# Re-pipelined tile schedule: split, whole-product and turned buffers re-laid out, right-hand loads merged, all five engine programs reordered

A Trainium2 kernel in raw Bass, reviewed for correctness before it was run.

## The reference

~~~python
import numpy as np
import jax
import jax.numpy as jnp
def _softmax(x, axis=-1):
    return jax.nn.softmax(x, axis=axis)
def _gelu(x):
    return jax.nn.gelu(x, approximate=True)
def _silu(x):
    return jax.nn.silu(x)
def _sigmoid(x):
    return jax.nn.sigmoid(x)
def _layernorm(x, axis=-1, eps=1e-05):
    m = jnp.mean(x, axis=axis, keepdims=True)
    v = jnp.var(x, axis=axis, keepdims=True)
    return (x - m) / jnp.sqrt(v + eps)
def _scatter_add(tgt, idx, src, axis=0):
    return tgt.at[idx].add(src)
def _segment_sum(src, seg, n):
    return jax.ops.segment_sum(src, seg, n)
kernel_name = 'mk_rec_standalone_d1_rec_r8_120f6f'
def setup_inputs(seed: int=0):
    np.random.seed(seed)
    _w = jnp.asarray
    def _rec_inputs():
        import jax
        import jax.numpy as jnp
        _rk = jax.random.key(seed)
        r_x = -0.000611745 + 1.00059 * jax.random.normal(jax.random.fold_in(_rk, 1), (2048, 39, 16), jnp.float32)
        return r_x
    r_x = _rec_inputs()
    def _L0_rec_setup():
        import jax, jax.numpy as jnp
        import numpy as np
        key = jax.random.key(seed)
        k1, k2, k3 = jax.random.split(key, 3)
        B, M, D = (512, 39, 16)
        H = [128, 128]
        x = jax.random.normal(k1, (B, M, D), dtype=jnp.float32)
        W0 = jax.random.normal(k2, (1, M * M, H[0]), dtype=jnp.float32) * 0.05
        W1 = jax.random.normal(k3, (1, M * H[0], H[1]), dtype=jnp.float32) * 0.05
        return {'x': x, 'W0': W0, 'W1': W1}
    _L0_rec_all = _L0_rec_setup()
    _L0_rec_in = {k: v for k, v in _L0_rec_all.items() if k in ('W0', 'W1')}
    del _L0_rec_all
    return {'r_x': r_x, 'L0_rec_W0': _L0_rec_in['W0'], 'L0_rec_W1': _L0_rec_in['W1']}
def reference(r_x, L0_rec_W0, L0_rec_W1):
    import jax
    import jax.numpy as jnp
    def _L0_rec_ref(x, W0, W1):
        import jax, jax.numpy as jnp
        import numpy as np
        m = x.shape[1]
        x0 = x
        xk = x
        outs = []
        for W in (W0, W1):
            Hk = xk.shape[1]
            Hn = W.shape[-1]
            Wr = W.reshape(m, Hk, Hn)
            xk = jnp.einsum('bid,bjd,ijh->bhd', x0, xk, Wr)
            outs.append(xk)
        result = jnp.concatenate(outs, axis=1)
        return jnp.sum(result, axis=-1)
    y = _L0_rec_ref(r_x, L0_rec_W0, L0_rec_W1)
    return y
_drawn_inputs = setup_inputs
def setup_inputs(seed=0):
    import zlib
    import numpy as np
    out = dict(_drawn_inputs(seed))
    spreads = {}
    factors = {}
    for name, (base, spread) in spreads.items():
        noise = np.random.default_rng([zlib.crc32(name.encode()), seed]).standard_normal(out[name].shape)
        drawn = base * np.exp(spread * noise) if base else spread * noise
        out[name] = jnp.asarray(drawn.astype(out[name].dtype))
    for name, factor in factors.items():
        out[name] = (out[name] * factor).astype(out[name].dtype)
    return out
~~~

## The kernel before

This version passed the check below.

~~~python
from contextlib import ExitStack
import numpy as np
import concourse.bass as bass
from concourse import mybir
F32 = mybir.dt.float32
F32R = mybir.dt.float32r
ALU = mybir.AluOpType
COPY = mybir.ActivationFunctionType.Copy
SQUARE = mybir.ActivationFunctionType.Square
P = 128
B, M, D = 2048, 39, 16
H = 128
GC = 512
NG = B * D // GC
TILES = 7
FULL = TILES - 1
LEFT = range(18, 30)
LEFT_HI, LEFT_HI2, LEFT_LO = 0, M, 2 * M
NQ = GC // P
BQ = P // D
MI = M + 1
CB = 8
NB = CB * GC // D
NCH = NG // CB
LO_ROW = 64
LO_AT = 2 * M
REP = (0, 2, 4)
LOADED = (1, 3, 5)
WHOLE = (1, 3)
SPLIT = (0, 2, 4, 5)
POOL_PROD = (1, 3)
DVE_PROD = (0, 2, 4, 5)
POOL_LOW = (2, 5)
DVE_LOW = (0, 4, FULL)
HIGHS = (*SPLIT, FULL)
ORDER = (*HIGHS, *WHOLE)
MAINS = [0, 1, 2, 3, None, 4, 5, FULL]
NW = 4
PIECES = -(-M // NW)
STEPS = len(MAINS)
SLOT = {0: 0, 2: 1, "turn": 2, 4: 3}
FILL_AT = {1: ("turn", 0), 2: (4, 0), 5: (0, 1), 7: (2, 1)}
RING = 4
G_AT = {4: (0, 1), 5: (2,), 6: (3,)}
XSB = 4
PPG = 2
def pair_slots():
    left = set(LEFT)
    cap = [FULL * len(range(v, P, M)) for v in range(M)]
    own = {(i, i): i for i in range(M) if i not in left}
    for i in range(M):
        for s in range(1, (M + 1) // 2):
            j = (i + s) % M
            own[min(i, j), max(i, j)] = i
    count = [0] * M
    for v in own.values():
        count[v] += 1
    for v in range(M):
        while count[v] < cap[v]:
            back, queue, found = {v: None}, [v], None
            while queue and found is None:
                a = queue.pop(0)
                for u in range(M):
                    if u not in back and own[min(u, a), max(u, a)] == u:
                        back[u] = a
                        queue.append(u)
                        if count[u] > cap[u]:
                            found = u
                            break
            u = found
            while back[u] is not None:
                a = back[u]
                own[min(u, a), max(u, a)] = a
                u = a
            count[found] -= 1
            count[v] += 1
    assert count == cap
    free = {v: [(t, m) for t in range(FULL) for m in range(v, P, M)] for v in range(M)}
    slots = [(*free[v].pop(), v, i + j - v) for (i, j), v in sorted(own.items())]
    for i in LEFT:
        slots += [(FULL, r + i, i, i) for r in (LEFT_HI, LEFT_HI2, LEFT_LO)]
    return slots
def build(nc, xa, xb, xd, w0a, w0b, w1, sel, ident, out):
    with ExitStack() as ctx:
        def sb(name, shape, dt=F32):
            return ctx.enter_context(nc.sbuf_tensor(name, shape, dt))
        def sem(name):
            return ctx.enter_context(nc.semaphore(name))
        w0h = sb("w0h", [P, len(HIGHS), H], F32R)
        w0l = sb("w0l", [P, len(HIGHS), H], F32R)
        w0w = sb("w0w", [P, len(WHOLE), H])
        selr = sb("selr", [P, len(REP), P], F32R)
        w1h = sb("w1h", [P, M, H], F32R)
        w1l = sb("w1l", [P, M, H], F32R)
        gh = sb("gh", [P, MI, NB], F32R)
        gl = sb("gl", [P, MI, NB], F32R)
        xs = sb("xs", [P, XSB, GC])
        xhl = sb("xhl", [P, 2, GC], F32R)
        xr = sb("xr", [P, len(LOADED), GC])
        f = sb("f", [P, RING, GC])
        fh = sb("fh", [P, RING, GC], F32R)
        fl = sb("fl", [P, RING, GC], F32R)
        x1 = sb("x1", [P, 2, GC])
        x1th = sb("x1th", [P, 2, NQ, H], F32R)
        x1tl = sb("x1tl", [P, 2, NQ, H], F32R)
        xdr = sb("xdr", [P, 2, NQ, MI])
        xdhl = sb("xdhl", [P, 2, NQ, 2, MI], F32R)
        xbd = sb("xbd", [P, 2, NQ, 2, BQ, MI], F32R)
        outs = sb("outs", [P, 2, NB])
        idn = sb("idn", [P, P])
        ring = ctx.enter_context(nc.psum_tensor("ring", [P, RING, GC], F32))
        acc = ctx.enter_context(nc.psum_tensor("acc", [P, 2, GC], F32))
        pg = ctx.enter_context(nc.psum_tensor("pg", [P, 2, GC], F32))
        f_flat = f[:, :, :].rearrange("p s c -> p (s c)")
        x1_flat = x1[:, :, :].rearrange("p s c -> p (s c)")
        sel_raw = f_flat[:, 0:len(REP) * P]
        w0a_raw = f_flat[:, 2 * GC:2 * GC + TILES * H]
        w0b_raw = x1_flat[:, 0:TILES * H]
        consts_in = sem("consts_in")
        ident_in = sem("ident_in")
        sel_ready = sem("sel_ready")
        w0_sum = sem("w0_sum")
        w0_high = sem("w0_high")
        w0_ready = sem("w0_ready")
        xbd_zero = sem("xbd_zero")
        w1_in = sem("w1_in")
        w1_high = sem("w1_high")
        w1_ready = sem("w1_ready")
        xs_in = [sem(f"xs_in{n}") for n in range(XSB)]
        x_high = sem("x_high")
        x_low = sem("x_low")
        xr_in = [sem(f"xr_in{n}") for n in range(len(LOADED))]
        xd_in = [sem("xd_in0"), sem("xd_in1")]
        xd_high = sem("xd_high")
        xd_low = sem("xd_low")
        xbd_in = [sem("xbd_in0"), sem("xbd_in1")]
        rep_done = sem("rep_done")
        prod_dve = sem("prod_dve")
        prod_pool = sem("prod_pool")
        high_done = sem("high_done")
        low_dve = sem("low_dve")
        low_pool = sem("low_pool")
        main_done = sem("main_done")
        x1_ready = sem("x1_ready")
        turned = sem("turned")
        x1t_high = sem("x1t_high")
        x1t_low = sem("x1t_low")
        g_done = sem("g_done")
        g_high = sem("g_high")
        g_low = sem("g_low")
        fin_done = sem("fin_done")
        out1_ready = sem("out1_ready")
        out2_ready = sem("out2_ready")
        outs_dma = sem("outs_dma")
        def tile_n(g, t):
            return TILES * g + t + 1
        def nth_of(tiles, g, t):
            return len(tiles) * g + tiles.index(t) + 1
        def nth(j, gi, bufs):
            return CB // bufs * j + gi // bufs + 1
        def wait_product(eng, g, t):
            if t in POOL_PROD:
                eng.wait_ge(prod_pool, nth_of(POOL_PROD, g, t))
            else:
                eng.wait_ge(prod_dve, nth_of(DVE_PROD, g, t))
        def wait_high(eng, g, t):
            eng.wait_ge(high_done, nth_of(HIGHS, g, t))
        def wait_low(eng, g, t):
            if t in POOL_LOW:
                eng.wait_ge(low_pool, nth_of(POOL_LOW, g, t))
            else:
                eng.wait_ge(low_dve, nth_of(DVE_LOW, g, t))
        def wait_f_free(eng, g, gi, t, first):
            if not (first and gi == 0 and t < RING):
                dg, dt = before(gi, t, RING)
                if dt in WHOLE:
                    eng.wait_ge(main_done, tile_n(g + dg, dt))
                else:
                    wait_high(eng, g + dg, dt)
                    wait_low(eng, g + dg, dt)
        def buf(gi, t):
            return (TILES * gi + t) % RING
        def before(gi, t, back):
            n = t - back
            return (0, n) if n >= 0 else (-1, n + TILES)
        def g_at(gi, q):
            b0 = ((gi - 1) % CB) * (NB // CB) + q * BQ
            return slice(b0, b0 + BQ)
        def g_psum(q):
            return pg[:, q % 2, 0:BQ * MI].rearrange("p (b i) -> p i b", b=BQ)
        block = ctx.enter_context(nc.Block())
        @block.sync
        def _(sp):
            def load_x(j, gi):
                sp.dma_start(xs[:, gi % XSB, :], xa[CB * j + gi]).then_inc(xs_in[gi % XSB], 16)
            def load_right(g, n):
                sp.dma_start(xr[:, n, :], xb[g, n]).then_inc(xr_in[n], 16)
            def load_xd(j, gi):
                sp.dma_start(xdr[:, gi % 2, :, :], xd[CB * j + gi]).then_inc(xd_in[gi % 2], 16)
            def w1_load(p):
                n = min(NW, M - NW * p)
                if p:
                    sp.wait_ge(w1_ready, p)
                sp.dma_start(outs[:, :, :].rearrange("p a b -> p (a b)")[:, 0:n * H],
                             w1[:, NW * p * H:(NW * p + n) * H])\
                  .then_inc(w1_in if p < PIECES - 1 else outs_dma, 16)
            def blocks(g, gi, first):
                sp.wait_ge(xd_low, g + 1)
                if first:
                    sp.wait_ge(xbd_zero, 1)
                s = gi % 2
                for b in range(BQ):
                    rows = slice(D * b, D * b + D)
                    sp.dma_start(xbd[rows, s, :, :, b, :].rearrange("p q s i -> p (q s) i").bitcast(F32),
                                 xdhl[rows, s, :, :, :].rearrange("p q s i -> p (q s) i").bitcast(F32))\
                      .then_inc(xbd_in[s], 16)
            def send(c):
                sp.wait_ge(out1_ready, c + 1)
                sp.wait_ge(out2_ready, c + 1)
                sp.dma_start(out[c], outs[:, :, :]).then_inc(outs_dma, 16)
            def chunk(j, first, last):
                for gi in range(CB):
                    g = CB * j + gi
                    if not (last and gi == CB - 1):
                        for n in (0, 1):
                            wait_product(sp, g, LOADED[n])
                            load_right(g + 1, n)
                    if not (first and gi == 0):
                        sp.wait_ge(main_done, TILES * g)
                    if not (last and gi + XSB - 1 >= CB):
                        load_x(j, gi + XSB - 1)
                    blocks(g, gi, first and gi < 2)
                    if not (last and gi + 2 >= CB):
                        load_xd(j, gi + 2)
                    if not (last and gi == CB - 1):
                        wait_product(sp, g, LOADED[2])
                        load_right(g + 1, 2)
                    if gi == 2 and not first:
                        send(j - 1)
                    if first:
                        for p in range(PPG * gi + 1, min(PPG * (gi + 1) + 1, PIECES)):
                            w1_load(p)
            load_x(0, 0)
            sp.dma_start(sel_raw, sel).then_inc(consts_in, 16)
            sp.dma_start(w0a_raw, w0a).then_inc(consts_in, 16)
            sp.dma_start(w0b_raw, w0b).then_inc(consts_in, 16)
            for n in range(len(LOADED)):
                load_right(0, n)
            load_xd(0, 0)
            load_xd(0, 1)
            sp.dma_start(idn[:, :], ident).then_inc(ident_in, 16)
            load_x(0, 1)
            load_x(0, 2)
            w1_load(0)
            chunk(0, True, False)
            with sp.Fori(1, NCH - 1) as j:
                chunk(j, False, False)
            chunk(NCH - 1, False, True)
            send(NCH - 1)
            sp.wait_ge(outs_dma, 16 * (NCH + 1))
        @block.tensor
        def _(pe):
            def fill_rep(g, gi, t, first):
                if not (first and gi == 0):
                    wait_product(pe, g - 1, t)
                if t == 0:
                    pe.wait_ge(x_low, g + 1)
                nc.tensor.matmul(ring[:, SLOT[t], :], selr[:, REP.index(t), :], xhl[:, gi % 2, :],
                                 start=True, stop=True).then_inc(rep_done, 1)
            def fill_turn(g, gi, fresh):
                pe.wait_ge(x1_ready, g + 1)
                if not fresh:
                    pe.wait_ge(x1t_low, g)
                for q in range(NQ):
                    last = nc.tensor.transpose(ring[:, SLOT["turn"], q * H:(q + 1) * H],
                                               x1[:, gi % 2, q * P:(q + 1) * P], idn[:, :])
                last.then_inc(turned, 1)
            def main(g, gi, t, fresh):
                if t == 0 and not fresh:
                    pe.wait_ge(x1_ready, g - 1)
                s, o = buf(gi, t), acc[:, gi % 2, :]
                if t in WHOLE:
                    wait_product(pe, g, t)
                    nc.tensor.matmul(o, w0w[:, WHOLE.index(t), :], f[:, s, :], start=False, stop=False)\
                      .then_inc(main_done, 1)
                    return
                wait_high(pe, g, t)
                wait_low(pe, g, t)
                wh, wl = w0h[:, HIGHS.index(t), :], w0l[:, HIGHS.index(t), :]
                if t < FULL:
                    nc.tensor.matmul(o, wh, fh[:, s, :], start=t == 0, stop=False)
                    nc.tensor.matmul(o, wl, fh[:, s, :], start=False, stop=False)
                    nc.tensor.matmul(o, wh, fl[:, s, :], start=False, stop=False).then_inc(main_done, 1)
                else:
                    nc.tensor.matmul(o, wl, fh[:, s, :], start=False, stop=True).then_inc(main_done, 1)
            def g_tile(j, g, gi, q, fresh, after_final):
                s = gi % 2
                if q == 0:
                    pe.wait_ge(x1t_low, g + 1)
                    pe.wait_ge(xbd_in[s], 16 * BQ * nth(j, gi, 2))
                    if after_final is not None:
                        pe.wait_ge(out2_ready, after_final)
                if not (fresh and q < 2):
                    pe.wait_ge(g_low, NQ * g + q - 1)
                o = pg[:, q % 2, 0:BQ * MI]
                xh = xbd[:, s, q, 0, :, :].rearrange("p b i -> p (b i)")
                xl = xbd[:, s, q, 1, :, :].rearrange("p b i -> p (b i)")
                nc.tensor.matmul(o, x1th[:, s, q, :], xh, start=True, stop=False)
                nc.tensor.matmul(o, x1th[:, s, q, :], xl, start=False, stop=False)
                nc.tensor.matmul(o, x1tl[:, s, q, :], xh, start=False, stop=True).then_inc(g_done, 1)
            def final(c):
                pe.wait_ge(g_low, CB * NQ * (c + 1))
                pe.wait_ge(w1_ready, PIECES)
                o = pg[:, 0, 0:NB]
                for i in range(M):
                    nc.tensor.matmul(o, w1h[:, i, :], gh[:, i, :], start=i == 0, stop=False)
                    nc.tensor.matmul(o, w1l[:, i, :], gh[:, i, :], start=False, stop=False)
                    last = nc.tensor.matmul(o, w1h[:, i, :], gl[:, i, :], start=False, stop=i == M - 1)
                last.then_inc(fin_done, 1)
            def chunk(j, first, last):
                for gi in range(CB):
                    g = CB * j + gi
                    for k in range(STEPS):
                        if k in FILL_AT:
                            what, ahead = FILL_AT[k]
                            if what == "turn":
                                if not (first and gi == 0):
                                    fill_turn(g - 1, gi - 1, first and gi == 1)
                            elif not (last and gi + ahead >= CB):
                                fill_rep(g + ahead, gi + ahead, what, first)
                        if MAINS[k] is not None:
                            main(g, gi, MAINS[k], first and gi < 2)
                        if not (first and gi == 0):
                            for q in G_AT.get(k, ()):
                                g_tile(j, g - 1, gi - 1, q, first and gi == 1,
                                       j if gi == 1 and not first else None)
                        if k == 0 and gi == 1 and not first:
                            final(j - 1)
            pe.wait_ge(sel_ready, 1)
            fill_rep(0, 0, 0, True)
            fill_rep(0, 0, 2, True)
            pe.wait_ge(w0_ready, 3)
            pe.wait_ge(ident_in, 16)
            chunk(0, True, False)
            with pe.Fori(1, NCH - 1) as j:
                chunk(j, False, False)
            chunk(NCH - 1, False, True)
            fill_turn(NG - 1, CB - 1, False)
            for q in range(NQ):
                g_tile(NCH - 1, NG - 1, CB - 1, q, False, None)
            final(NCH - 1)
        @block.scalar
        def _(act):
            def high(g, gi, t, first):
                s = buf(gi, t)
                if not (first and gi == 0 and t < RING):
                    dg, dt = before(gi, t, RING)
                    act.wait_ge(main_done, tile_n(g + dg, dt))
                if t < FULL:
                    wait_product(act, g, t)
                    nc.scalar.activation(fh[:, s, :], f[:, s, :], COPY).then_inc(high_done, 1)
                else:
                    wait_f_free(act, g, gi, t, first)
                    nc.scalar.activation(f[96:P, s, :], xs[96:P, gi % XSB, :], SQUARE)
                    nc.scalar.activation(fh[:, s, :], xs[:, gi % XSB, :], SQUARE).then_inc(high_done, 1)
            def x1_out(g, gi):
                act.wait_ge(main_done, tile_n(g, FULL))
                nc.scalar.activation(x1[:, gi % 2, :], acc[:, gi % 2, :], COPY).then_inc(x1_ready, 1)
            def x_split(j, gi, first):
                g = CB * j + gi
                act.wait_ge(xs_in[gi % XSB], 16 * nth(j, gi, XSB))
                if not first:
                    act.wait_ge(rep_done, len(REP) * (g - 1))
                nc.scalar.activation(xhl[:, gi % 2, :], xs[:, gi % XSB, :], COPY).then_inc(x_high, 1)
            def xd_split(j, gi, first):
                g = CB * j + gi
                act.wait_ge(xd_in[gi % 2], 16 * nth(j, gi, 2))
                if not first:
                    act.wait_ge(xbd_in[gi % 2], 16 * BQ * (nth(j, gi, 2) - 1))
                nc.scalar.activation(xdhl[:, gi % 2, :, 0, :], xdr[:, gi % 2, :, :], COPY).then_inc(xd_high, 1)
            def turned_high(g, gi):
                act.wait_ge(turned, g + 1)
                nc.scalar.activation(x1th[:, gi % 2, :, :],
                                     ring[:, SLOT["turn"], :].rearrange("p (q h) -> p q h", h=H), COPY)\
                  .then_inc(x1t_high, 1)
            def g_high_part(g, gi, q, freed):
                act.wait_ge(g_done, NQ * g + q + 1)
                if q == 0 and freed is not None:
                    act.wait_ge(fin_done, freed)
                    act.wait_ge(out1_ready, freed)
                nc.scalar.activation(gh[:, :, g_at(gi + 1, q)], g_psum(q), COPY).then_inc(g_high, 1)
            def final_out(c):
                act.wait_ge(fin_done, c + 1)
                act.wait_ge(outs_dma, 16 * (c + 1))
                nc.scalar.activation(outs[:, 1, :], pg[:, 0, 0:NB], COPY).then_inc(out2_ready, 1)
            def w1_piece(p):
                n = min(NW, M - NW * p)
                if p < PIECES - 1:
                    act.wait_ge(w1_in, 16 * (p + 1))
                else:
                    act.wait_ge(outs_dma, 16)
                nc.scalar.activation(w1h[:, NW * p:NW * p + n, :],
                                     outs[:, :, :].rearrange("p a b -> p (a b)")[:, 0:n * H], COPY)\
                  .then_inc(w1_high, 1)
            def chunk(j, first, last):
                for gi in range(CB):
                    g = CB * j + gi
                    prev = not (first and gi == 0)
                    more = not (last and gi == CB - 1)
                    piece = PPG * gi if first else PIECES
                    high(g, gi, 0, first)
                    if prev and not (first and gi == 1):
                        g_high_part(g - 2, gi - 2, 3, None)
                    if more:
                        x_split(j, gi + 1, first and gi == 0)
                    if prev:
                        x1_out(g - 1, gi - 1)
                    high(g, gi, 2, first)
                    if gi == 1 and not first:
                        final_out(j - 1)
                    if more:
                        xd_split(j, gi + 1, first and gi == 0)
                    if prev:
                        turned_high(g - 1, gi - 1)
                    if piece < PIECES:
                        w1_piece(piece)
                    high(g, gi, 4, first)
                    high(g, gi, 5, first)
                    if prev:
                        g_high_part(g - 1, gi - 1, 0, j if gi == 1 and not first else None)
                        g_high_part(g - 1, gi - 1, 1, None)
                    if piece + 1 < PIECES:
                        w1_piece(piece + 1)
                    high(g, gi, 6, first)
                    if prev:
                        g_high_part(g - 1, gi - 1, 2, None)
            x_split(0, 0, True)
            xd_split(0, 0, True)
            act.wait_ge(consts_in, 48)
            nc.scalar.activation(selr[:, :, :], sel_raw.rearrange("p (t m) -> p t m", m=P), COPY)\
              .then_inc(sel_ready, 1)
            act.wait_ge(w0_sum, 1)
            n = len(HIGHS)
            nc.scalar.activation(w0h[:, :, :], w0a_raw[:, 0:n * H].rearrange("p (t h) -> p t h", h=H), COPY)\
              .then_inc(w0_high, 1)
            nc.scalar.activation(w0l[:, n - 1, :], w0b_raw[:, (n - 1) * H:n * H], COPY).then_inc(w0_high, 1)
            chunk(0, True, False)
            with act.Fori(1, NCH - 1) as j:
                chunk(j, False, False)
            chunk(NCH - 1, False, True)
            g_high_part(NG - 2, CB - 2, 3, None)
            x1_out(NG - 1, CB - 1)
            turned_high(NG - 1, CB - 1)
            for q in range(NQ):
                g_high_part(NG - 1, CB - 1, q, None)
            final_out(NCH - 1)
        @block.vector
        def _(dve):
            def product(j, gi, t, first):
                g = CB * j + gi
                if t in REP:
                    dve.wait_ge(rep_done, nth_of(REP, g, t))
                    right = ring[:, SLOT[t], :]
                else:
                    dve.wait_ge(xr_in[LOADED.index(t)], 16 * (g + 1))
                    right = xr[:, LOADED.index(t), :]
                wait_f_free(dve, g, gi, t, first)
                nc.vector.tensor_tensor(f[:, buf(gi, t), :], right, xs[:, gi % XSB, :], ALU.mult)\
                  .then_inc(prod_dve, 1)
            def low(g, gi, t):
                s = buf(gi, t)
                wait_high(dve, g, t)
                if t < FULL:
                    nc.vector.tensor_tensor(fl[:, s, :], f[:, s, :], fh[:, s, :], ALU.subtract)\
                      .then_inc(low_dve, 1)
                else:
                    nc.vector.tensor_tensor(fh[96:P, s, :], f[96:P, s, :], fh[96:P, s, :], ALU.subtract)\
                      .then_inc(low_dve, 1)
            def turned_low(g, gi):
                dve.wait_ge(x1t_high, g + 1)
                nc.vector.tensor_tensor(x1tl[:, gi % 2, :, :],
                                        ring[:, SLOT["turn"], :].rearrange("p (q h) -> p q h", h=H),
                                        x1th[:, gi % 2, :, :], ALU.subtract).then_inc(x1t_low, 1)
            def g_low_part(g, gi, q):
                dve.wait_ge(g_high, NQ * g + q + 1)
                nc.vector.tensor_tensor(gl[:, :, g_at(gi + 1, q)], g_psum(q), gh[:, :, g_at(gi + 1, q)],
                                        ALU.subtract).then_inc(g_low, 1)
            def chunk(j, first, last):
                for gi in range(CB):
                    g = CB * j + gi
                    prev = not (first and gi == 0)
                    low(g, gi, 0)
                    if prev and not (first and gi == 1):
                        g_low_part(g - 2, gi - 2, 3)
                    product(j, gi, 2, first)
                    if prev:
                        turned_low(g - 1, gi - 1)
                    product(j, gi, 4, first)
                    low(g, gi, 4)
                    product(j, gi, 5, first)
                    if not (last and gi == CB - 1):
                        product(j, gi + 1, 0, False)
                    if prev:
                        g_low_part(g - 1, gi - 1, 0)
                        g_low_part(g - 1, gi - 1, 1)
                    low(g, gi, 6)
                    if prev:
                        g_low_part(g - 1, gi - 1, 2)
            dve.wait_ge(consts_in, 48)
            n = len(SPLIT)
            nc.vector.tensor_tensor(w0a_raw[:, 0:n * H], w0a_raw[:, 0:n * H], w0b_raw[:, 0:n * H],
                                    ALU.add).then_inc(w0_sum, 1)
            nc.vector.tensor_tensor(w0w[:, :, :],
                                    w0a_raw[:, (n + 1) * H:TILES * H].rearrange("p (t h) -> p t h", h=H),
                                    w0b_raw[:, (n + 1) * H:TILES * H].rearrange("p (t h) -> p t h", h=H),
                                    ALU.add).then_inc(w0_ready, 1)
            dve.wait_ge(w0_high, 2)
            nc.vector.tensor_tensor(w0l[:, 0:n, :], w0a_raw[:, 0:n * H].rearrange("p (t h) -> p t h", h=H),
                                    w0h[:, 0:n, :], ALU.subtract).then_inc(w0_ready, 1)
            last = w0b_raw[:, n * H:(n + 1) * H]
            nc.vector.tensor_tensor(last, last, w0l[:, n, :], ALU.subtract).then_inc(w0_sum, 1)
            dve.wait_ge(w0_sum, 2)
            nc.vector.tensor_tensor(w0l[:, n, :], last, w0h[:, n, :], ALU.add).then_inc(w0_ready, 1)
            dve.wait_ge(w0_ready, 3)
            dve.wait_ge(sel_ready, 1)
            product(0, 0, 0, True)
            chunk(0, True, False)
            with dve.Fori(1, NCH - 1) as j:
                chunk(j, False, False)
            chunk(NCH - 1, False, True)
            g_low_part(NG - 2, CB - 2, 3)
            turned_low(NG - 1, CB - 1)
            for q in range(NQ):
                g_low_part(NG - 1, CB - 1, q)
        @block.gpsimd
        def _(pool):
            def product(j, gi, t, first):
                g = CB * j + gi
                pool.wait_ge(xr_in[LOADED.index(t)], 16 * (g + 1))
                pool.wait_ge(xs_in[gi % XSB], 16 * nth(j, gi, XSB))
                wait_f_free(pool, g, gi, t, first)
                nc.gpsimd.tensor_tensor(f[:, buf(gi, t), :], xr[:, LOADED.index(t), :], xs[:, gi % XSB, :],
                                        ALU.mult).then_inc(prod_pool, 1)
            def low(g, gi, t):
                s = buf(gi, t)
                wait_high(pool, g, t)
                nc.gpsimd.tensor_tensor(fl[:, s, :], f[:, s, :], fh[:, s, :], ALU.subtract)\
                  .then_inc(low_pool, 1)
            def x_split(g, gi):
                pool.wait_ge(x_high, g + 1)
                nc.gpsimd.tensor_tensor(xhl[LO_ROW:P, gi % 2, :], xs[LO_ROW:P, gi % XSB, :],
                                        xhl[LO_ROW:P, gi % 2, :], ALU.subtract).then_inc(x_low, 1)
            def xd_split(g, gi):
                pool.wait_ge(xd_high, g + 1)
                nc.gpsimd.tensor_tensor(xdhl[:, gi % 2, :, 1, :], xdr[:, gi % 2, :, :], xdhl[:, gi % 2, :, 0, :],
                                        ALU.subtract).then_inc(xd_low, 1)
            def w1_piece(p):
                n = min(NW, M - NW * p)
                pool.wait_ge(w1_high, p + 1)
                nc.gpsimd.tensor_tensor(w1l[:, NW * p:NW * p + n, :],
                                        outs[:, :, :].rearrange("p a b -> p (a b)")[:, 0:n * H]
                                        .rearrange("p (n h) -> p n h", h=H),
                                        w1h[:, NW * p:NW * p + n, :], ALU.subtract).then_inc(w1_ready, 1)
            def first_out(c):
                pool.wait_ge(g_low, CB * NQ * (c + 1))
                pool.wait_ge(outs_dma, 16 * (c + 1))
                nc.gpsimd.tensor_tensor(outs[:, 0, :], gh[:, M, :], gl[:, M, :], ALU.add)\
                  .then_inc(out1_ready, 1)
            def chunk(j, first, last):
                for gi in range(CB):
                    g = CB * j + gi
                    more = not (last and gi == CB - 1)
                    piece = PPG * gi if first else PIECES
                    if more:
                        pool.wait_ge(prod_pool, len(POOL_PROD) * g + 1)
                        x_split(g + 1, gi + 1)
                        pool.wait_ge(x_low, g + 2)
                    product(j, gi, 3, first)
                    low(g, gi, 2)
                    if more:
                        xd_split(g + 1, gi + 1)
                    if piece < PIECES:
                        w1_piece(piece)
                    if gi == 1 and not first:
                        first_out(j - 1)
                    low(g, gi, 5)
                    if piece + 1 < PIECES:
                        w1_piece(piece + 1)
                    if more:
                        product(j, gi + 1, 1, False)
            nc.gpsimd.memset(xbd[:, :, :, :, :, :].rearrange("p u q s b i -> p (u q s b i)").bitcast(F32), 0.0)\
              .then_inc(xbd_zero, 1)
            pool.wait_ge(xbd_zero, 1)
            x_split(0, 0)
            pool.wait_ge(x_low, 1)
            xd_split(0, 0)
            pool.wait_ge(w0_ready, 3)
            pool.wait_ge(sel_ready, 1)
            product(0, 0, 1, True)
            chunk(0, True, False)
            with pool.Fori(1, NCH - 1) as j:
                chunk(j, False, False)
            chunk(NCH - 1, False, True)
            first_out(NCH - 1)
def kernel(r_x, L0_rec_W0, L0_rec_W1):
    import concourse.bacc as bacc
    from concourse.bass_utils import run_bass_kernel_spmd
    x = np.asarray(r_x)
    w0 = np.asarray(L0_rec_W0).reshape(M, M, H)
    w1 = np.asarray(L0_rec_W1).reshape(M, H, H)
    xt = x.transpose(1, 0, 2).reshape(M, NG, GC)
    xa = np.ascontiguousarray(xt[np.arange(P) % M].transpose(1, 0, 2))
    xo = np.ones((B * D, MI), x.dtype)
    xo[:, 0:M] = x.transpose(0, 2, 1).reshape(B * D, M)
    xd = np.ascontiguousarray(xo.reshape(NG, NQ, P, MI).transpose(0, 2, 1, 3))
    right = np.zeros((FULL, P), np.int64)
    w0a = np.zeros((P, TILES, H), w0.dtype)
    w0b = np.zeros((P, TILES, H), w0.dtype)
    sel = np.zeros((P, len(REP), P), np.float32)
    for t, m, i, j in pair_slots():
        if t < FULL or not LEFT_HI2 <= m < LEFT_LO:
            w0a[m, ORDER.index(t)] = w0[i, j]
        if i != j or (t == FULL and LEFT_HI2 <= m < LEFT_LO):
            w0b[m, ORDER.index(t)] = w0[j, i]
        if t < FULL:
            right[t, m] = j
        if t in REP:
            sel[j, REP.index(t), m] = 1.0
            sel[LO_AT + j, REP.index(t), m] = 1.0
    xb = np.ascontiguousarray(xt[right[list(LOADED)]].transpose(2, 0, 1, 3))
    arrays = {
        "xa": xa, "xb": xb, "xd": xd,
        "w0a": w0a.reshape(P, TILES * H), "w0b": w0b.reshape(P, TILES * H),
        "w1": np.ascontiguousarray(w1.transpose(1, 0, 2)).reshape(P, M * H),
        "sel": sel.reshape(P, len(REP) * P), "ident": np.eye(P, dtype=np.float32),
    }
    nc = bacc.Bacc("TRN2", target_bir_lowering=False, num_devices=1)
    args = [nc.dram_tensor(f"{n}_dram", a.shape, F32, kind="ExternalInput").ap() for n, a in arrays.items()]
    out = nc.dram_tensor("out_dram", (NCH, P, 2, NB), F32, kind="ExternalOutput").ap()
    build(nc, *args, out)
    r = run_bass_kernel_spmd(nc, [{f"{n}_dram": a for n, a in arrays.items()}], core_ids=[0])
    got = r.results[0]["out_dram"]
    return np.ascontiguousarray(got.transpose(0, 3, 2, 1)).reshape(B, 2 * H)
~~~

## The change

With the change each group's first tiles start one group early: products, high parts and low parts of tiles 0 and 2 and the product of tile 1 for group g+1 are made during group g, so TensorE can start a group without waiting. The four-slot ring of `f` and `fh` now holds only the five split tiles. The two whole-precision products get their own buffer `fw`, and the low parts get one slot per tile in `fl`. The space comes from keeping a single copy of `x1th` and `x1tl`. The right-hand operands of tiles 3 and 5 arrive in one DMA, and tile 1's arrives a group earlier.

~~~diff
--- before.py
+++ after.py
@@ -38,9 +38,9 @@
 NW = 4
 PIECES = -(-M // NW)
 STEPS = len(MAINS)
 SLOT = {0: 0, 2: 1, "turn": 2, 4: 3}
-FILL_AT = {1: ("turn", 0), 2: (4, 0), 5: (0, 1), 7: (2, 1)}
+FILL_AT = {1: ("turn",), 4: (0, 2), 5: (4,)}
 RING = 4
 G_AT = {4: (0, 1), 5: (2,), 6: (3,)}
 XSB = 4
 PPG = 2
@@ -98,12 +98,13 @@
         xhl = sb("xhl", [P, 2, GC], F32R)
         xr = sb("xr", [P, len(LOADED), GC])
         f = sb("f", [P, RING, GC])
         fh = sb("fh", [P, RING, GC], F32R)
-        fl = sb("fl", [P, RING, GC], F32R)
+        fl = sb("fl", [P, len(SPLIT), GC], F32R)
+        fw = sb("fw", [P, len(WHOLE), GC])
         x1 = sb("x1", [P, 2, GC])
-        x1th = sb("x1th", [P, 2, NQ, H], F32R)
-        x1tl = sb("x1tl", [P, 2, NQ, H], F32R)
+        x1th = sb("x1th", [P, NQ, H], F32R)
+        x1tl = sb("x1tl", [P, NQ, H], F32R)
         xdr = sb("xdr", [P, 2, NQ, MI])
         xdhl = sb("xdhl", [P, 2, NQ, 2, MI], F32R)
         xbd = sb("xbd", [P, 2, NQ, 2, BQ, MI], F32R)
         outs = sb("outs", [P, 2, NB])
@@ -128,9 +129,9 @@
         w1_ready = sem("w1_ready")
         xs_in = [sem(f"xs_in{n}") for n in range(XSB)]
         x_high = sem("x_high")
         x_low = sem("x_low")
-        xr_in = [sem(f"xr_in{n}") for n in range(len(LOADED))]
+        xr_in = [sem("xr_in0"), sem("xr_in1")]
         xd_in = [sem("xd_in0"), sem("xd_in1")]
         xd_high = sem("xd_high")
         xd_low = sem("xd_low")
         xbd_in = [sem("xbd_in0"), sem("xbd_in1")]
@@ -169,21 +170,22 @@
             if t in POOL_LOW:
                 eng.wait_ge(low_pool, nth_of(POOL_LOW, g, t))
             else:
                 eng.wait_ge(low_dve, nth_of(DVE_LOW, g, t))
+        def buf(gi, t):
+            return (len(HIGHS) * gi + HIGHS.index(t)) % RING
+        def before(t):
+            n = HIGHS.index(t) - RING
+            return (0, HIGHS[n]) if n >= 0 else (-1, HIGHS[n + len(HIGHS)])
         def wait_f_free(eng, g, gi, t, first):
-            if not (first and gi == 0 and t < RING):
-                dg, dt = before(gi, t, RING)
-                if dt in WHOLE:
-                    eng.wait_ge(main_done, tile_n(g + dg, dt))
-                else:
-                    wait_high(eng, g + dg, dt)
-                    wait_low(eng, g + dg, dt)
-        def buf(gi, t):
-            return (TILES * gi + t) % RING
-        def before(gi, t, back):
-            n = t - back
-            return (0, n) if n >= 0 else (-1, n + TILES)
+            if t in WHOLE:
+                if not (first and gi == 0):
+                    eng.wait_ge(main_done, tile_n(g - 1, t))
+                return
+            dg, dt = before(t)
+            if not (first and gi == 0 and dg < 0):
+                wait_high(eng, g + dg, dt)
+                wait_low(eng, g + dg, dt)
         def g_at(gi, q):
             b0 = ((gi - 1) % CB) * (NB // CB) + q * BQ
             return slice(b0, b0 + BQ)
         def g_psum(q):
@@ -192,10 +194,11 @@
         @block.sync
         def _(sp):
             def load_x(j, gi):
                 sp.dma_start(xs[:, gi % XSB, :], xa[CB * j + gi]).then_inc(xs_in[gi % XSB], 16)
-            def load_right(g, n):
-                sp.dma_start(xr[:, n, :], xb[g, n]).then_inc(xr_in[n], 16)
+            def load_right(g, first_slot, slots):
+                to = slice(first_slot, first_slot + slots)
+                sp.dma_start(xr[:, to, :], xb[g, :, to, :]).then_inc(xr_in[first_slot], 16)
             def load_xd(j, gi):
                 sp.dma_start(xdr[:, gi % 2, :, :], xd[CB * j + gi]).then_inc(xd_in[gi % 2], 16)
             def w1_load(p):
                 n = min(NW, M - NW * p)
@@ -220,22 +223,21 @@
                 sp.dma_start(out[c], outs[:, :, :]).then_inc(outs_dma, 16)
             def chunk(j, first, last):
                 for gi in range(CB):
                     g = CB * j + gi
-                    if not (last and gi == CB - 1):
-                        for n in (0, 1):
-                            wait_product(sp, g, LOADED[n])
-                            load_right(g + 1, n)
                     if not (first and gi == 0):
                         sp.wait_ge(main_done, TILES * g)
                     if not (last and gi + XSB - 1 >= CB):
                         load_x(j, gi + XSB - 1)
+                    if not (last and gi == CB - 1):
+                        wait_product(sp, g, LOADED[1])
+                        wait_product(sp, g, LOADED[2])
+                        load_right(g + 1, 1, 2)
                     blocks(g, gi, first and gi < 2)
                     if not (last and gi + 2 >= CB):
                         load_xd(j, gi + 2)
-                    if not (last and gi == CB - 1):
-                        wait_product(sp, g, LOADED[2])
-                        load_right(g + 1, 2)
+                        wait_product(sp, g + 1, LOADED[0])
+                        load_right(g + 2, 0, 1)
                     if gi == 2 and not first:
                         send(j - 1)
                     if first:
                         for p in range(PPG * gi + 1, min(PPG * (gi + 1) + 1, PIECES)):
@@ -243,16 +245,18 @@
             load_x(0, 0)
             sp.dma_start(sel_raw, sel).then_inc(consts_in, 16)
             sp.dma_start(w0a_raw, w0a).then_inc(consts_in, 16)
             sp.dma_start(w0b_raw, w0b).then_inc(consts_in, 16)
-            for n in range(len(LOADED)):
-                load_right(0, n)
+            load_right(0, 0, 1)
+            load_right(0, 1, 2)
             load_xd(0, 0)
             load_xd(0, 1)
             sp.dma_start(idn[:, :], ident).then_inc(ident_in, 16)
             load_x(0, 1)
             load_x(0, 2)
             w1_load(0)
+            wait_product(sp, 0, LOADED[0])
+            load_right(1, 0, 1)
             chunk(0, True, False)
             with sp.Fori(1, NCH - 1) as j:
                 chunk(j, False, False)
             chunk(NCH - 1, False, True)
@@ -277,21 +281,22 @@
                 last.then_inc(turned, 1)
             def main(g, gi, t, fresh):
                 if t == 0 and not fresh:
                     pe.wait_ge(x1_ready, g - 1)
-                s, o = buf(gi, t), acc[:, gi % 2, :]
+                o = acc[:, gi % 2, :]
                 if t in WHOLE:
                     wait_product(pe, g, t)
-                    nc.tensor.matmul(o, w0w[:, WHOLE.index(t), :], f[:, s, :], start=False, stop=False)\
+                    nc.tensor.matmul(o, w0w[:, WHOLE.index(t), :], fw[:, WHOLE.index(t), :], start=False, stop=False)\
                       .then_inc(main_done, 1)
                     return
                 wait_high(pe, g, t)
                 wait_low(pe, g, t)
+                s = buf(gi, t)
                 wh, wl = w0h[:, HIGHS.index(t), :], w0l[:, HIGHS.index(t), :]
                 if t < FULL:
                     nc.tensor.matmul(o, wh, fh[:, s, :], start=t == 0, stop=False)
                     nc.tensor.matmul(o, wl, fh[:, s, :], start=False, stop=False)
-                    nc.tensor.matmul(o, wh, fl[:, s, :], start=False, stop=False).then_inc(main_done, 1)
+                    nc.tensor.matmul(o, wh, fl[:, SPLIT.index(t), :], start=False, stop=False).then_inc(main_done, 1)
                 else:
                     nc.tensor.matmul(o, wl, fh[:, s, :], start=False, stop=True).then_inc(main_done, 1)
             def g_tile(j, g, gi, q, fresh, after_final):
                 s = gi % 2
@@ -304,11 +309,11 @@
                     pe.wait_ge(g_low, NQ * g + q - 1)
                 o = pg[:, q % 2, 0:BQ * MI]
                 xh = xbd[:, s, q, 0, :, :].rearrange("p b i -> p (b i)")
                 xl = xbd[:, s, q, 1, :, :].rearrange("p b i -> p (b i)")
-                nc.tensor.matmul(o, x1th[:, s, q, :], xh, start=True, stop=False)
-                nc.tensor.matmul(o, x1th[:, s, q, :], xl, start=False, stop=False)
-                nc.tensor.matmul(o, x1tl[:, s, q, :], xh, start=False, stop=True).then_inc(g_done, 1)
+                nc.tensor.matmul(o, x1th[:, q, :], xh, start=True, stop=False)
+                nc.tensor.matmul(o, x1th[:, q, :], xl, start=False, stop=False)
+                nc.tensor.matmul(o, x1tl[:, q, :], xh, start=False, stop=True).then_inc(g_done, 1)
             def final(c):
                 pe.wait_ge(g_low, CB * NQ * (c + 1))
                 pe.wait_ge(w1_ready, PIECES)
                 o = pg[:, 0, 0:NB]
@@ -321,14 +326,14 @@
                 for gi in range(CB):
                     g = CB * j + gi
                     for k in range(STEPS):
                         if k in FILL_AT:
-                            what, ahead = FILL_AT[k]
-                            if what == "turn":
-                                if not (first and gi == 0):
-                                    fill_turn(g - 1, gi - 1, first and gi == 1)
-                            elif not (last and gi + ahead >= CB):
-                                fill_rep(g + ahead, gi + ahead, what, first)
+                            for what in FILL_AT[k]:
+                                if what == "turn":
+                                    if not (first and gi == 0):
+                                        fill_turn(g - 1, gi - 1, first and gi == 1)
+                                elif not (last and gi == CB - 1):
+                                    fill_rep(g + 1, gi + 1, what, first)
                         if MAINS[k] is not None:
                             main(g, gi, MAINS[k], first and gi < 2)
                         if not (first and gi == 0):
                             for q in G_AT.get(k, ()):
@@ -338,8 +343,9 @@
                             final(j - 1)
             pe.wait_ge(sel_ready, 1)
             fill_rep(0, 0, 0, True)
             fill_rep(0, 0, 2, True)
+            fill_rep(0, 0, 4, True)
             pe.wait_ge(w0_ready, 3)
             pe.wait_ge(ident_in, 16)
             chunk(0, True, False)
             with pe.Fori(1, NCH - 1) as j:
@@ -352,10 +358,10 @@
         @block.scalar
         def _(act):
             def high(g, gi, t, first):
                 s = buf(gi, t)
-                if not (first and gi == 0 and t < RING):
-                    dg, dt = before(gi, t, RING)
+                dg, dt = before(t)
+                if not (first and gi == 0 and dg < 0):
                     act.wait_ge(main_done, tile_n(g + dg, dt))
                 if t < FULL:
                     wait_product(act, g, t)
                     nc.scalar.activation(fh[:, s, :], f[:, s, :], COPY).then_inc(high_done, 1)
@@ -379,9 +385,9 @@
                     act.wait_ge(xbd_in[gi % 2], 16 * BQ * (nth(j, gi, 2) - 1))
                 nc.scalar.activation(xdhl[:, gi % 2, :, 0, :], xdr[:, gi % 2, :, :], COPY).then_inc(xd_high, 1)
             def turned_high(g, gi):
                 act.wait_ge(turned, g + 1)
-                nc.scalar.activation(x1th[:, gi % 2, :, :],
+                nc.scalar.activation(x1th[:, :, :],
                                      ring[:, SLOT["turn"], :].rearrange("p (q h) -> p q h", h=H), COPY)\
                   .then_inc(x1t_high, 1)
             def g_high_part(g, gi, q, freed):
                 act.wait_ge(g_done, NQ * g + q + 1)
@@ -407,34 +413,37 @@
                     g = CB * j + gi
                     prev = not (first and gi == 0)
                     more = not (last and gi == CB - 1)
                     piece = PPG * gi if first else PIECES
-                    high(g, gi, 0, first)
                     if prev and not (first and gi == 1):
                         g_high_part(g - 2, gi - 2, 3, None)
+                    if prev:
+                        x1_out(g - 1, gi - 1)
                     if more:
                         x_split(j, gi + 1, first and gi == 0)
                     if prev:
-                        x1_out(g - 1, gi - 1)
-                    high(g, gi, 2, first)
+                        turned_high(g - 1, gi - 1)
+                    high(g, gi, 4, first)
+                    high(g, gi, 5, first)
+                    high(g, gi, FULL, first)
+                    if more:
+                        xd_split(j, gi + 1, first and gi == 0)
                     if gi == 1 and not first:
                         final_out(j - 1)
-                    if more:
-                        xd_split(j, gi + 1, first and gi == 0)
-                    if prev:
-                        turned_high(g - 1, gi - 1)
                     if piece < PIECES:
                         w1_piece(piece)
-                    high(g, gi, 4, first)
-                    high(g, gi, 5, first)
                     if prev:
                         g_high_part(g - 1, gi - 1, 0, j if gi == 1 and not first else None)
+                    if more:
+                        high(g + 1, gi + 1, 0, False)
+                    if prev:
                         g_high_part(g - 1, gi - 1, 1, None)
+                    if more:
+                        high(g + 1, gi + 1, 2, False)
+                    if prev:
+                        g_high_part(g - 1, gi - 1, 2, None)
                     if piece + 1 < PIECES:
                         w1_piece(piece + 1)
-                    high(g, gi, 6, first)
-                    if prev:
-                        g_high_part(g - 1, gi - 1, 2, None)
             x_split(0, 0, True)
             xd_split(0, 0, True)
             act.wait_ge(consts_in, 48)
             nc.scalar.activation(selr[:, :, :], sel_raw.rearrange("p (t m) -> p t m", m=P), COPY)\
@@ -443,8 +452,10 @@
             n = len(HIGHS)
             nc.scalar.activation(w0h[:, :, :], w0a_raw[:, 0:n * H].rearrange("p (t h) -> p t h", h=H), COPY)\
               .then_inc(w0_high, 1)
             nc.scalar.activation(w0l[:, n - 1, :], w0b_raw[:, (n - 1) * H:n * H], COPY).then_inc(w0_high, 1)
+            high(0, 0, 0, True)
+            high(0, 0, 2, True)
             chunk(0, True, False)
             with act.Fori(1, NCH - 1) as j:
                 chunk(j, False, False)
             chunk(NCH - 1, False, True)
@@ -461,50 +472,52 @@
                 if t in REP:
                     dve.wait_ge(rep_done, nth_of(REP, g, t))
                     right = ring[:, SLOT[t], :]
                 else:
-                    dve.wait_ge(xr_in[LOADED.index(t)], 16 * (g + 1))
+                    dve.wait_ge(xr_in[min(LOADED.index(t), 1)], 16 * (g + 1))
                     right = xr[:, LOADED.index(t), :]
                 wait_f_free(dve, g, gi, t, first)
                 nc.vector.tensor_tensor(f[:, buf(gi, t), :], right, xs[:, gi % XSB, :], ALU.mult)\
                   .then_inc(prod_dve, 1)
             def low(g, gi, t):
                 s = buf(gi, t)
                 wait_high(dve, g, t)
                 if t < FULL:
-                    nc.vector.tensor_tensor(fl[:, s, :], f[:, s, :], fh[:, s, :], ALU.subtract)\
+                    nc.vector.tensor_tensor(fl[:, SPLIT.index(t), :], f[:, s, :], fh[:, s, :], ALU.subtract)\
                       .then_inc(low_dve, 1)
                 else:
                     nc.vector.tensor_tensor(fh[96:P, s, :], f[96:P, s, :], fh[96:P, s, :], ALU.subtract)\
                       .then_inc(low_dve, 1)
             def turned_low(g, gi):
                 dve.wait_ge(x1t_high, g + 1)
-                nc.vector.tensor_tensor(x1tl[:, gi % 2, :, :],
+                nc.vector.tensor_tensor(x1tl[:, :, :],
                                         ring[:, SLOT["turn"], :].rearrange("p (q h) -> p q h", h=H),
-                                        x1th[:, gi % 2, :, :], ALU.subtract).then_inc(x1t_low, 1)
+                                        x1th[:, :, :], ALU.subtract).then_inc(x1t_low, 1)
             def g_low_part(g, gi, q):
                 dve.wait_ge(g_high, NQ * g + q + 1)
                 nc.vector.tensor_tensor(gl[:, :, g_at(gi + 1, q)], g_psum(q), gh[:, :, g_at(gi + 1, q)],
                                         ALU.subtract).then_inc(g_low, 1)
             def chunk(j, first, last):
                 for gi in range(CB):
                     g = CB * j + gi
                     prev = not (first and gi == 0)
-                    low(g, gi, 0)
+                    more = not (last and gi == CB - 1)
                     if prev and not (first and gi == 1):
                         g_low_part(g - 2, gi - 2, 3)
-                    product(j, gi, 2, first)
+                    product(j, gi, 4, first)
+                    product(j, gi, 5, first)
                     if prev:
                         turned_low(g - 1, gi - 1)
-                    product(j, gi, 4, first)
                     low(g, gi, 4)
-                    product(j, gi, 5, first)
-                    if not (last and gi == CB - 1):
+                    if more:
                         product(j, gi + 1, 0, False)
+                        product(j, gi + 1, 2, False)
+                    low(g, gi, FULL)
                     if prev:
                         g_low_part(g - 1, gi - 1, 0)
                         g_low_part(g - 1, gi - 1, 1)
-                    low(g, gi, 6)
+                    if more:
+                        low(g + 1, gi + 1, 0)
                     if prev:
                         g_low_part(g - 1, gi - 1, 2)
             dve.wait_ge(consts_in, 48)
             n = len(SPLIT)
@@ -523,8 +536,10 @@
             nc.vector.tensor_tensor(w0l[:, n, :], last, w0h[:, n, :], ALU.add).then_inc(w0_ready, 1)
             dve.wait_ge(w0_ready, 3)
             dve.wait_ge(sel_ready, 1)
             product(0, 0, 0, True)
+            product(0, 0, 2, True)
+            low(0, 0, 0)
             chunk(0, True, False)
             with dve.Fori(1, NCH - 1) as j:
                 chunk(j, False, False)
             chunk(NCH - 1, False, True)
@@ -535,17 +550,17 @@
         @block.gpsimd
         def _(pool):
             def product(j, gi, t, first):
                 g = CB * j + gi
-                pool.wait_ge(xr_in[LOADED.index(t)], 16 * (g + 1))
+                pool.wait_ge(xr_in[min(LOADED.index(t), 1)], 16 * (g + 1))
                 pool.wait_ge(xs_in[gi % XSB], 16 * nth(j, gi, XSB))
                 wait_f_free(pool, g, gi, t, first)
-                nc.gpsimd.tensor_tensor(f[:, buf(gi, t), :], xr[:, LOADED.index(t), :], xs[:, gi % XSB, :],
+                nc.gpsimd.tensor_tensor(fw[:, WHOLE.index(t), :], xr[:, LOADED.index(t), :], xs[:, gi % XSB, :],
                                         ALU.mult).then_inc(prod_pool, 1)
             def low(g, gi, t):
                 s = buf(gi, t)
                 wait_high(pool, g, t)
-                nc.gpsimd.tensor_tensor(fl[:, s, :], f[:, s, :], fh[:, s, :], ALU.subtract)\
+                nc.gpsimd.tensor_tensor(fl[:, SPLIT.index(t), :], f[:, s, :], fh[:, s, :], ALU.subtract)\
                   .then_inc(low_pool, 1)
             def x_split(g, gi):
                 pool.wait_ge(x_high, g + 1)
                 nc.gpsimd.tensor_tensor(xhl[LO_ROW:P, gi % 2, :], xs[LO_ROW:P, gi % XSB, :],
@@ -570,34 +585,33 @@
                 for gi in range(CB):
                     g = CB * j + gi
                     more = not (last and gi == CB - 1)
                     piece = PPG * gi if first else PIECES
-                    if more:
-                        pool.wait_ge(prod_pool, len(POOL_PROD) * g + 1)
+                    product(j, gi, 3, first)
+                    if more:
+                        wait_product(pool, g, 3)
                         x_split(g + 1, gi + 1)
                         pool.wait_ge(x_low, g + 2)
-                    product(j, gi, 3, first)
-                    low(g, gi, 2)
-                    if more:
-                        xd_split(g + 1, gi + 1)
+                    low(g, gi, 5)
                     if piece < PIECES:
                         w1_piece(piece)
+                    if more:
+                        product(j, gi + 1, 1, False)
+                        xd_split(g + 1, gi + 1)
                     if gi == 1 and not first:
                         first_out(j - 1)
-                    low(g, gi, 5)
+                    if more:
+                        low(g + 1, gi + 1, 2)
                     if piece + 1 < PIECES:
                         w1_piece(piece + 1)
-                    if more:
-                        product(j, gi + 1, 1, False)
             nc.gpsimd.memset(xbd[:, :, :, :, :, :].rearrange("p u q s b i -> p (u q s b i)").bitcast(F32), 0.0)\
               .then_inc(xbd_zero, 1)
             pool.wait_ge(xbd_zero, 1)
             x_split(0, 0)
             pool.wait_ge(x_low, 1)
             xd_split(0, 0)
-            pool.wait_ge(w0_ready, 3)
-            pool.wait_ge(sel_ready, 1)
             product(0, 0, 1, True)
+            low(0, 0, 2)
             chunk(0, True, False)
             with pool.Fori(1, NCH - 1) as j:
                 chunk(j, False, False)
             chunk(NCH - 1, False, True)
@@ -626,9 +640,9 @@
             right[t, m] = j
         if t in REP:
             sel[j, REP.index(t), m] = 1.0
             sel[LO_AT + j, REP.index(t), m] = 1.0
-    xb = np.ascontiguousarray(xt[right[list(LOADED)]].transpose(2, 0, 1, 3))
+    xb = np.ascontiguousarray(xt[right[list(LOADED)]].transpose(2, 1, 0, 3))
     arrays = {
         "xa": xa, "xb": xb, "xd": xd,
         "w0a": w0a.reshape(P, TILES * H), "w0b": w0b.reshape(P, TILES * H),
         "w1": np.ascontiguousarray(w1.transpose(1, 0, 2)).reshape(P, M * H),
~~~

## The check

The check is the build for the chip, then a run in the instruction-level simulator with its race detector on. The run must end, and the outputs must be finite and agree with the reference within bounds. The ways it can end:

A. it passes
B. a data race: two accesses to the same memory (SBUF, PSUM or DRAM) that nothing orders, a PSUM bank conflict among them
C. a semaphore race: a wait that different increments can meet, or an increment or clear that is not ordered with a wait and can change what the wait sees
D. deadlock or hang: instructions wait on each other for ever, whether the build finds the cycle, the simulator stops, or the run times out
E. NaN or inf turns up in an output or on the way
F. wrong values: finite, but they differ from the reference by more than the check allows
G. a read of memory that was never written or still holds another tile's data, or an access out of bounds
H. the build refuses the kernel: no space, an operand or instruction that the hardware rules do not allow, or a check of the builder such as low-precision accumulation
I. the chip stops the program with an error

## The review, before the run

**`f` ring.** `buf` is `(5*gi + index) % 4`. Eight groups advance it by 40, so the chunk seam and `gi + 1 == 8` agree. The tile four back is 2, 4, 5, 6 of the previous group for tiles 0, 2, 4, 5, and tile 0 of the same group for FULL. `before` returns exactly these. `wait_f_free` waits for that tile's high and low parts, which are now the only readers of `f`. Safe.

**`fh`.** `high` waits `main_done` of the tile four back, and `main` itself waited for that tile's low part. Safe.

**`fl`, one slot per tile.** `low` waits only for `high`. `high(g+1, t)` waits for main 2, 4, 5 or 6 of g for t = 0, 2, 4, 5. Each comes after main(g, t), the reader of the slot. Safe.

**`fw`.** The Pool product waits `main_done >= tile_n(g - 1, t)`, whose increment sits on the matmul that reads it. The dropped Pool waits on `w0_ready` and `sel_ready` guarded constants staged in `f`, and `fw` does not overlap `f`.

**Staged constants.** `sel_raw` lies in `f` slot 0 and `w0a_raw` in slots 2 and 3. DVE still waits `w0_ready` 3 and `sel_ready` before its first product. `w0b_raw` lies in `x1`, first overwritten after `main_done` 7.

**`x1th` and `x1tl`, now single.** This place deserves the least trust. `turned_high(g)` runs in ACT's group g+1, after `g_high_part(g-1, gi-1, 3)` has waited `g_done` for the last matmul reading the old copy. It also waits `turned`, raised by a transpose behind those matmuls. DVE's `turned_low` follows `x1t_high`. The drain after the last chunk keeps this order.

**`xr` loads.** Slot 0 is loaded for g = 0 and 1 in the prologue, then 2 to 63 from `load_right(g + 2, 0, 1)`. Each reload waits for the Pool product that read the slot. Slots 1 and 2 wait for both products 3 and 5. Each semaphore has one DMA in flight, so `16 * (g + 1)` has one meaning. The host transpose gives [NG, 128, 3, GC], matching `xb[g, :, to, :]`.

**Increment order.** `high_done` runs 0, 2, then 4, 5, 6, 0', 2'. `prod_dve` runs 0, 2, then 4, 5, 0', 2'. `prod_pool` runs 1, then 3, 1'. `low_dve` runs 0, then 4, 6, 0'. `low_pool` runs 2, then 5, 2'. `rep_done` runs 0, 2, 4. All match `nth_of`, and `more` trims the tail.

**PSUM.** Every `fill_rep` in a chunk waits for the DVE product that last read its bank. `x_split(g+1)` waits `rep_done` 3g before replacing `xhl`. The turn bank waits `x1t_low`. `pg` and `acc` keep their waits, and all eight banks are used as before.

**Deadlock.** The new early waits were followed round the engines. ACT's `turned_high` needs fill_turn(g-1), which needs `x1_out`, placed earlier on ACT. `high(g+1, 2)` needs main(g, 4), whose own waits are for high and low of (g, 4), both earlier. `final(j-1)` needs `g_low_part(g-2, gi-2, 3)`, first on DVE. ACT's gi = 1 wait on `out1_ready` needs Pool work that does not sit behind that wait.

SP's wait for product(g+1, 1) needs loads from SP's earlier groups only. In chunk 0, w1 piece 2g precedes that product on Pool and was loaded before SP's group g. Piece 2g+1 follows it. No cycle found.

**Input reuse.** `load_x(g+3)` reuses the slot of g-1 after `main_done` 7g, which covers every reader. Lookahead reaches only g+1. `blocks` and `xdhl` keep their waits, and g_tile(g-2) precedes main 6 of g-1.

**Pool partition shift.** `x_split` at row 64 is still fenced by waits on the preceding product and its own `x_low`.

**Space and numerics.** `fw` adds 4096 bytes per partition and the turned buffers release 4096. The total stays 211,712 bytes, below the roughly 208 KiB that the Trainium skill's SBUF page gives as usable. Arithmetic, dtypes and summation order are unchanged.

A 0.90, B 0.04, C 0.01, D 0.02, E 0.003, F 0.01, G 0.005, H 0.01, I 0.002

Forecast: A

## The result

The version passed the check.

## Which parts matter

Each of these was run through the same check:

- the change without its part at lines 281 to 342 (from `s, o = buf(gi, t), acc[:, gi % 2, :]`) of the kernel before: was refused by the build ("ValueError: not enough values to unpack (expected 2, got 1) /   line 652, in kernel: build(nc, *args, out) /   line 265, in build: @block.tensor")

## Why

The run decides the main point: the build, the simulated run, the race detector and the output comparison all came out clean. What follows is read from the code. The slips named were not run.

**Rings.** `buf` numbers only the five tiles in `HIGHS`, so the tile four back is 2, 4, 5 or 6 of the previous group for tiles 0, 2, 4 and 5. For FULL it is tile 0 of the same group. `before(t)` returns the same tiles, and both `wait_f_free` and `high` use it. The two expressions had to change together. The old `before` counted seven tiles per group, and with the new `buf` it would have named the wrong tile.

**`fl` by tile.** `low` has no wait of its own for the slot to be free. The order comes through `wait_high`: `high(g+1, t)` first waits `main_done` of `before(t)`, which in every case is later than main(g, t), the last reader of that `fl` slot. A ring distance that pointed at a tile ahead of main(g, t) would have removed this hidden protection.

**`fw`.** `eng.wait_ge(main_done, tile_n(g - 1, t))` names the matmul that read the previous product. The dropped `w0_ready` and `sel_ready` waits on Pool guarded constants staged in `f`, where Pool no longer writes.

**One copy of `x1th` and `x1tl`.** On PE, the readers for group g-2 are issued at steps 4 to 6 of group g-1. The transpose for g-1 is issued at step 1 of group g. `act.wait_ge(turned, g + 1)` therefore puts the overwrite behind them, and `turned_low` follows through `x1t_high`. `g_high_part(g - 2, gi - 2, 3)`, earlier on ACT, waits `g_done` for the same readers.

**Early tiles and deadlock.** On ACT, `high(g + 1, gi + 1, 0, False)` stands between `g_high_part` 0 and 1, and it waits for product(g+1, 0). On DVE that product stands before `g_low_part(g - 1, gi - 1, 1)`, which waits for `g_high_part` 1. The product comes first, so the chain runs forward. With the product below that low part, ACT would wait for a product behind DVE's wait, and DVE for a high part behind ACT's wait: a cycle.

PE closes the rest of the chain. `fill_rep` for tiles 0 and 2 of g+1 is issued at step 4, before the g tiles of that step. `high(g+1, 2)` needs main(g, 4), which does not depend on it.

**Loads.** Slot 0 of `xr` is reloaded for g+2 after `wait_product(sp, g + 1, LOADED[0])`. That product had itself waited for the preceding load, so one DMA is in flight per semaphore and `16 * (g + 1)` has one meaning. Slots 1 and 2 wait for both of their products. The host `transpose(2, 1, 0, 3)` puts partitions second, as `xb[g, :, to, :]` needs.

**The run with a part left out.** Without the PE part the build stopped with "not enough values to unpack (expected 2, got 1)". The new `FILL_AT` holds tuples of names, and the old loop unpacks a pair; step 1 gives `("turn",)`. The failure comes while the program is being built, so it shows only that this part and the table belong together. It says nothing about the `fw`, `fl` or `x1th` orderings. Whether any single wait is indispensable is not settled.

## On a chip

The Trainium skill's page "VectorE: DVE Perf Modes" names a trn2 bug in which dense semaphore increments from one engine can deadlock another; this kernel increments on most instructions of several engines, and no chip run is shown. No run above measures time, so whether the earlier start of tiles 0, 1 and 2 saves any is open.

## The review in hindsight

The forecast was right. The step that decided it was tying each buffer's new index to its new wait: "`before` returns exactly these" for the ring, and for `fl` the observation that `high(g+1, t)` already waits past the slot's reader.

The single copy of `x1th` was picked as the least trusted place and closed by the `g_done` and `turned` waits.

There is a gap in the deadlock part. "The new early waits were followed round the engines" is stated, but the tightest interleaving is not written out: ACT's `high(g+1, 0)` between two `g_high_part` calls, against DVE's product(g+1, 0) before `g_low_part` 1. The order of those lines on the two engines is what excludes that cycle, and the review shows only neighbouring chains.

## What to carry to other kernels

When a ring is renumbered, check the slot index and the "who was here before" function as a pair, for every tile and across the group seam. When a buffer loses its second copy or a writer has no free-slot wait of its own, find the wait it inherits and confirm that it lies past the last reader. When work is moved one group ahead on several engines, write the instruction orders of all the engines involved side by side and follow every new wait. A table whose entry shape changes must change together with the loop that unpacks it; the build without the PE part stopped at that unpacking.
